# A change to a kernel

A Trainium2 kernel in raw Bass. Each change is traced through the code before it is run; then its result is given, and at the end why.

## The inputs

From the reference program:

~~~python
kernel_name = 'mk_adj_ffn_d1_adj_r2_bff4db'
_drawn_inputs = setup_inputs
def setup_inputs(seed: int=0):
    np.random.seed(seed)
    _w = jnp.asarray
    def _rec_inputs():
        import jax
        import jax.numpy as jnp
        _gk = jax.random.key(seed)
        x = -0.0002928 + 1 * jax.random.normal(jax.random.fold_in(_gk, 1), (64, 128, 128), jnp.float32)
        _w = (1.0 + jnp.arange(128, dtype=jnp.float32)) ** (-0.5)
        _w = _w / _w.mean()
        _pij = jnp.clip(0.03125 * _w[:, None] * _w[None, :], 0.0, 1.0)
        _a = jax.random.uniform(jax.random.fold_in(_gk, 2), (64, 128, 128)) < _pij
        adj = _a.astype(jnp.int32)
        return (x, adj)
    x, adj = _rec_inputs()
    def _L0_gnn_setup():
        import jax, jax.numpy as jnp
        import numpy as np
        ALPHA = 0.2
        NEG_BIG = -9000000000000000.0
        key = jax.random.key(seed)
        k1, k2, k3, k4 = jax.random.split(key, 4)
        B, N, Fin, Fout = (8, 1024, 128, 128)
        h = jax.random.normal(k1, (B, N, Fin), dtype=jnp.float32)
        adj = jax.random.randint(k2, (B, N, N), 0, 2, dtype=jnp.int32)
        gain = 1.414
        limW = gain * np.sqrt(6.0 / (Fin + Fout))
        W = jax.random.uniform(k3, (Fin, Fout), dtype=jnp.float32, minval=-limW, maxval=limW)
        lima = gain * np.sqrt(6.0 / (2 * Fout + 1))
        a = jax.random.uniform(k4, (2 * Fout, 1), dtype=jnp.float32, minval=-lima, maxval=lima)
        return {'h': h, 'adj': adj, 'W': W, 'a': a}
    _L0_gnn_all = _L0_gnn_setup()
    _L0_gnn_in = {k: v for k, v in _L0_gnn_all.items() if k in ('W', 'a')}
    del _L0_gnn_all
    def _L0_ffn_setup():
        import jax, jax.numpy as jnp
        import numpy as np
        D_MODEL = 128
        N_EXPERTS = 16
        HIDDEN = 256
        SCALE = 0.02
        key = jax.random.key(seed)
        ks = jax.random.split(key, 5)
        x = jax.random.normal(ks[0], (4, 4096, D_MODEL), dtype=jnp.float32)
        gate_w = jax.random.normal(ks[1], (D_MODEL, N_EXPERTS), dtype=jnp.float32) * SCALE
        gate_b = jnp.zeros((N_EXPERTS,), dtype=jnp.float32)
        w1 = jax.random.normal(ks[2], (N_EXPERTS, D_MODEL, HIDDEN), dtype=jnp.float32) * SCALE
        w2 = jax.random.normal(ks[3], (N_EXPERTS, D_MODEL, HIDDEN), dtype=jnp.float32) * SCALE
        w3 = jax.random.normal(ks[4], (N_EXPERTS, HIDDEN, D_MODEL), dtype=jnp.float32) * SCALE
        return {'x': x, 'gate_w': gate_w, 'gate_b': gate_b, 'w1': w1, 'w2': w2, 'w3': w3}
    _L0_ffn_all = _L0_ffn_setup()
    _L0_ffn_in = {k: v for k, v in _L0_ffn_all.items() if k in ('gate_w', 'gate_b', 'w1', 'w2', 'w3')}
    del _L0_ffn_all
    return {'x': x, 'adj': adj, 'L0_gnn_W': _L0_gnn_in['W'], 'L0_gnn_a': _L0_gnn_in['a'], 'L0_ffn_gate_w': _L0_ffn_in['gate_w'], 'L0_ffn_gate_b': _L0_ffn_in['gate_b'], 'L0_ffn_w1': _L0_ffn_in['w1'], 'L0_ffn_w2': _L0_ffn_in['w2'], 'L0_ffn_w3': _L0_ffn_in['w3']}
def setup_inputs(seed=0):
    import zlib
    import numpy as np
    out = dict(_drawn_inputs(seed))
    spreads = {'L0_ffn_gate_b': (0.0, 0.8)}
    factors = {'L0_ffn_gate_w': 8.0, 'L0_ffn_w1': 8.0, 'L0_ffn_w2': 8.0, 'L0_ffn_w3': 8.0}
    for name, (base, spread) in spreads.items():
        noise = np.random.default_rng([zlib.crc32(name.encode()), seed]).standard_normal(out[name].shape)
        drawn = base * np.exp(spread * noise) if base else spread * noise
        out[name] = jnp.asarray(drawn.astype(out[name].dtype))
    for name, factor in factors.items():
        out[name] = (out[name] * factor).astype(out[name].dtype)
    return out
~~~

## The kernel

This version passes the check below. Parts that the changes do not touch are left out, as marked.

~~~python
from contextlib import ExitStack
import concourse.bass as bass
from concourse import mybir
F32 = mybir.dt.float32
F32R = mybir.dt.float32r
F16 = mybir.dt.float16
BF16 = mybir.dt.bfloat16
I32 = mybir.dt.int32
U32 = mybir.dt.uint32
ALU = mybir.AluOpType
ACT = mybir.ActivationFunctionType
AX_X = mybir.AxisListType.X
P = 128
EPS = 1e-5
ALPHA = 0.2
NEG_BIG = -9000000000000000.0
def gnn_moe_kernel(nc, x, adj, gnn_w, gnn_a, gate_w, gate_b, w1, w2, w3, out):
    B, N, D = x.shape
    E, _, H = w1.shape
    assert N == P and D == P and H == 2 * P and E == 16
    Q = 4
    GROUPS = B // Q
    A = 4
    TOKENS = B * N
    K = 2
    REGION = TOKENS + P
    assert REGION % P == 0
    NOWHERE = K * TOKENS
    ROW = D + 4
    U = 16
    TILES = -(-(K * TOKENS // P + E - 1) // U) * U
    COUNT_BASE = REGION // P
    rows_dram = nc.dram_tensor("dispatched_rows", [E * REGION + P, ROW], F32).ap()
    result_dram = nc.dram_tensor("expert_results", [K * TOKENS, D], F32).ap()
    ctx = ExitStack()
    with ctx:
        def sb(name, shape, dt):
            return ctx.enter_context(nc.sbuf_tensor(name, shape, dt))
        def sem(name):
            return ctx.enter_context(nc.semaphore(name))
        bank = [ctx.enter_context(nc.psum_tensor(f"bank{i}", [P, 512], F32)) for i in range(8)]
        hT_ps, z_ps, wh_ps, pT_ps, o_ps, h2T_ps, logit_ps, rank_ps = bank
        xT_ps, mlp_ps, gT_ps, y_ps = bank[0:2], bank[2:4], bank[4:6], bank[6:8]
        x_all = sb("x_all", [P, B * D], F32)
        W = 4 * H
        w12_split = sb("w12_split", [P, E * W], F32R)
        w3s = sb("w3s", [P, E * 2 * D], F32)
        ident = sb("ident", [P, P], F32)
        ident_b = sb("ident_b", [P, P], BF16)
        before = sb("before", [P, P], F16)
        ones_h = sb("ones_h", [P, P], F16)
        ones_row = sb("ones_row", [1, P], F32)
        expert_no = sb("expert_no", [P, E], F32)
        dest_all = sb("dest_all", [P, K, B], I32)
# ... lines 55 to 74 left out
        rstd = sb("rstd", [P, 2 * Q], F32)
        shift = sb("shift", [P, 2 * Q], F32)
# ... lines 77 to 88 left out
        pre = sb("pre", [P, Q * D], F32)
        pay = sb("pay", [P, 2, K, Q, ROW], F32)
        h2T = sb("h2T", [P, Q * N], F32)
        logits = sb("logits", [P, Q, E], F32)
        top = sb("top", [P, Q, 8], F32)
        top_i = sb("top_i", [P, Q, 8], U32)
        gap = sb("gap", [P, B], F32)
        chosen = sb("chosen", [P, K, Q, E], F32)
        chosen_h = sb("chosen_h", [P, Q, E], F16)
        group_n = sb("group_n", [P, E], F32)
        count = sb("count", [P, E], F16)
        rank_of = sb("rank_of", [P, K, Q, E], F32)
        pos_f = sb("pos_f", [P, K, Q], F32)
        pos = sb("pos", [P, 2, K, Q], I32)
        gate = sb("gate", [P, K, B], F32)
        exp_gap = sb("exp_gap", [P, B], F32)
# ... lines 105 to 127 left out
        S = 4
# ... lines 129 to 131 left out
        gnn_in = sem("gnn_in")
        gate_in = sem("gate_in")
        adj_in = [sem(f"adj_in{i}") for i in range(A)]
        w12_in = sem("w12_in")
        w3_in = sem("w3_in")
        scattered = [[sem(f"scattered{i}_{k}") for k in range(K)] for i in range(2)]
        filled = sem("filled")
# ... lines 139 to 149 left out
        w12_hi_done = sem("w12_hi_done")
        w12_lo_done = sem("w12_lo_done")
# ... lines 152 to 154 left out
        h_done = sem("h_done")
        hT_done = sem("hT_done")
# ... lines 157 to 173 left out
        logit_done = sem("logit_done")
        chosen_done = sem("chosen_done")
        rank_done = sem("rank_done")
        count_done = sem("count_done")
        pos_done = sem("pos_done")
        ln_done = sem("ln_done")
        rs1_done = sem("rs1_done")
        rs2_done = sem("rs2_done")
        r_done = sem("r_done")
        rstd_done = sem("rstd_done")
        x_stats_done = sem("x_stats_done")
        x2_stats_done = sem("x2_stats_done")
        inv_done = sem("inv_done")
        pre_done = sem("pre_done")
        logit_copied = sem("logit_copied")
        top_done = sem("top_done")
        top_i_done = sem("top_i_done")
        gap_done = sem("gap_done")
        each_chosen = sem("each_chosen")
        group_n_done = sem("group_n_done")
        rank_of_done = sem("rank_of_done")
        pos_f_done = sem("pos_f_done")
        total_done = sem("total_done")
        end_done = sem("end_done")
        tab_step = sem("tab_step")
# ... lines 199 to 216 left out
        def wait(eng, s, value):
            if not isinstance(value, int) or value > 0:
                eng.wait_ge(s, value)
        def wait_apart(eng, *counts):
            if all(isinstance(n, int) for _, n in counts):
                for s, n in counts:
                    wait(eng, s, n)
                return
            counts = [(s, n if isinstance(n, int) else eng.to_reg(n)) for s, n in counts]
            eng.wait_ge(pool_const, 2)
            for s, n in counts:
                wait(eng, s, n)
        def valid(n, end):
            return not isinstance(n, int) or 0 <= n < end
        def iterations(eng, body):
            for it in range(-2, GROUPS + 3):
                body(it, it % 2)
        def tiles(eng, body):
            body(-1, U - 2)
            body(-1, U - 1)
            for j in range(U):
                body(0, j)
            with eng.Fori(1, TILES // U - 1) as trip:
                for j in range(U):
                    body(trip, j)
            for j in range(U):
                body(TILES // U - 1, j)
            for j in range(2):
                body(TILES // U, j)
        def tile_at(trip, j, ahead):
            trip, j = trip + (j + ahead) // U, (j + ahead) % U
            return trip * U + j, trip, j
        def slot_sent(g, slot):
            return 8 * Q * (g - slot)
        def cols(t, g, n=Q * D):
            return t[:, bass.ds(g * n, n)]
        def fill_up(eng, first, end):
            ends = [eng.alloc_register(f"end{e}") for e in range(first, end)]
            eng.wait_ge(end_done, 1)
            eng.reg_load(ends, end_i[0:1, first:end])
            for reg in ends:
                row = eng.snap(reg, donate=True, min_val=0, max_val=E * REGION - P)
                eng.dma_start(rows_dram[bass.ds(row, P), :], zero_rows[:, :]).then_inc(filled, 16)
        block = ctx.enter_context(nc.Block())
        @block.sync
        def _(sp):
            x_v = x.rearrange("b n f -> n b f")
            adj_v = adj.rearrange("b n m -> n b m")
            def load_x(g):
                sp.dma_start(x_all[:, g * Q * D:(g + 1) * Q * D].rearrange("p (q f) -> p q f", q=Q),
                             x_v[:, g * Q:(g + 1) * Q, :]).then_inc(x_in[g % A], 16)
            def load_adj(g):
                wait(sp, mask_done, g - A + 1)
                sp.dma_start(adj_s[:, g % A, :].rearrange("p (q m) -> p q m", q=Q),
                             adj_v[:, g * Q:(g + 1) * Q, :]).then_inc(adj_in[g % A], 16)
            def load_weights(e):
                for k, w in enumerate((w1, w2)):
                    sp.dma_start(w12_split[:, e * W + (2 + k) * H:e * W + (3 + k) * H].bitcast(F32),
                                 w[e, :, :]).then_inc(w12_in, 16)
                sp.dma_start(w3s[:, e * (2 * D):(e + 1) * (2 * D)].rearrange("p (c d) -> p c d", c=2),
                             w3[e, :, :].rearrange("(c p) d -> p c d", c=2)).then_inc(w3_in, 16)
            load_x(0)
            sp.dma_start(gw[:, :], gnn_w).then_inc(gnn_in, 16)
            sp.dma_start(a_col[:, :], gnn_a.rearrange("(k f) o -> f (k o)", k=2),
                         allow_slow_non_contiguous=True).then_inc(gnn_in, 16)
            load_adj(0)
            load_x(1)
# ... lines 284 to 302 left out
            def first_row(trip, j):
                return sp.value_load(table_r[j:j + 1, bass.ds(trip, 1)], min_val=0, max_val=E * REGION)
            def load_rows(first, trip, j):
                wait(sp, y_out[j], trip * 16)
                sp.dma_start(rows[:, j, :], rows_dram[bass.ds(first, P), :]).then_inc(rows_in[j], 16)
            AHEAD = 3
# ... lines 309 to 321 left out
            def load_res(g, s):
                wait(sp, sum_done, g - S + 1)
                for k in range(K):
                    sp.dma_start(res[:, s, k, :].rearrange("p (q d) -> p q d", q=Q),
                                 res_v[:, k, bass.ds(g * Q, Q), :]).then_inc(res_in[s][k], 16)
            for s in range(S):
                load_res(s, s)
# ... lines 329 to 333 left out
        def _(pool):
            nc.gpsimd.memset(ident[:, :], 0.0)
            nc.gpsimd.memset(ones_h[:, :], 1.0)
            nc.gpsimd.memset(before[:, :], 1.0).then_inc(pool_const, 1)
            pool.wait_ge(pool_const, 1)
            nc.gpsimd.affine_select(out=ident[:, :], in_=ident[:, :], compare_op=ALU.not_equal, fill=1.0,
                                    base=0, pattern=[[-1, P]], channel_multiplier=1)
            nc.gpsimd.affine_select(out=before[:, :], in_=before[:, :], compare_op=ALU.is_gt, fill=0.0,
                                    base=0, pattern=[[1, P]], channel_multiplier=-1)
            nc.gpsimd.iota(expert_no[:, :], [[1, E]], base=0, channel_multiplier=0,
                           allow_small_or_imprecise_dtypes=True)
            nc.gpsimd.iota(tile_no[:, :], [[1, U]], base=0, channel_multiplier=U,
                           allow_small_or_imprecise_dtypes=True)
            nc.gpsimd.iota(dest_all[:, :, :], [[TOKENS, K], [N, B]], base=0, channel_multiplier=1)
            nc.gpsimd.iota(count[:, :], [[COUNT_BASE, E]], base=0, channel_multiplier=0,
                           allow_small_or_imprecise_dtypes=True).then_inc(pool_const, 1)
            def scatter(g, slot):
                wait_apart(pool, (pos_done, g + 1),
                           (pay1_done, g + 1))
                for k in range(K):
                    for q in range(Q):
                        nc.gpsimd.indirect_dma_start(
                            out=rows_dram, out_offset=bass.IndirectOffsetOnAxis(
                                ap=pos[:, slot, k, q:q + 1].bitcast(U32), axis=0),
                            in_=pay[:, slot, k, q, :], in_offset=None,
                        ).then_inc(scattered[slot][k], 16)
            with pool.Fori(0, GROUPS // 2) as pair:
                scatter(pair * 2, 0)
                scatter(pair * 2 + 1, 1)
            def send_y(trip, j):
                wait_apart(pool, (y_copied, trip * U + (j + 1)))
                nc.gpsimd.indirect_dma_start(
                    out=result_dram, out_offset=bass.IndirectOffsetOnAxis(
                        ap=rows[:, j, D:D + 1].bitcast(U32), axis=0),
                    in_=y[:, j, :], in_offset=None, bounds_check=NOWHERE - 1, oob_is_err=False,
                ).then_inc(y_out[j], 16)
            with pool.Fori(0, TILES // U) as trip:
                for j in range(U):
                    send_y(trip, j)
            with pool.Fori(0, GROUPS // S) as trip:
                for s in range(S):
                    g = trip * S + s
                    pool.wait_ge(gated[0], g + 1)
                    nc.gpsimd.tensor_tensor(cols(x_all, g), cols(x_all, g), res[:, s, 0, :], ALU.add)\
                        .then_inc(first_added, 1)
        @block.tensor
        def _(pe):
            pe.wait_ge(pool_const, 2)
            pe.wait_ge(gnn_in, 32)
            nc.tensor.transpose(hT_ps[:, 0:P], gw[:, :], ident[:, :]).then_inc(gwT_done, 1)
            pe.wait_ge(gwT_copied, 1)
            pe.wait_ge(a_spread, 1)
            for k in range(2):
                last = nc.tensor.matmul(z_ps[:, k * P:(k + 1) * P], gwT[:, :], a_rep[:, k, :], start=True, stop=True)
            last.then_inc(wa_done, 1)
            pe.wait_ge(wa_copied, 1)
            def body(it, s):
                g = it
                if valid(g, GROUPS):
                    pe.wait_ge(h_done, g + 1)
                    wait(pe, hT_copied, g)
                    for q in range(Q):
                        last = nc.tensor.transpose(hT_ps[:, q * N:(q + 1) * N], h[:, q * D:(q + 1) * D], ident[:, :])
                    last.then_inc(hT_done, 1)
                g = it - 2
                if valid(g, GROUPS):
# ... lines 400 to 427 left out
                if valid(g, GROUPS):
# ... lines 429 to 432 left out
                    nc.tensor.matmul(z_ps[:, :], ident_b[:, :], mask[:, s, :], start=False, stop=True,
                                     skip_group_check=True).then_inc(z_done, 1)
                g = it - 3
                if valid(g, GROUPS):
                    if isinstance(g, int) and g == 0:
                        pe.wait_ge(gate_in, 16 * (1 + Q))
                    pe.wait_ge(h2T_copied, g + 1)
                    wait(pe, logit_copied, g)
                    nc.tensor.matmul(logit_ps[:, 0:Q * E], ones_row[:, :], bias_row[:, :, :], start=True, stop=False,
                                     skip_group_check=True)
                    for q in range(Q):
# ... lines 444 to 452 left out
                    last.then_inc(wh_done, 1)
                g = it - 3
                if valid(g, GROUPS):
                    pe.wait_ge(chosen_done, g + 1)
                    wait(pe, count_done, g)
                    wait(pe, rank_of_done, g)
                    nc.tensor.matmul(rank_ps[:, 0:Q * E], before[:, :], chosen_h[:, :, :], start=True, stop=False,
                                     skip_group_check=True)
                    nc.tensor.matmul(rank_ps[:, 0:Q * E], ones_h[:, :], count[:, :].unsqueeze(1).to_broadcast([P, Q, E]),
                                     start=False, stop=False, skip_group_check=True)
                    for r in range(1, Q):
                        last = nc.tensor.matmul(rank_ps[:, r * E:Q * E], ones_h[:, :], chosen_h[:, 0:Q - r, :],
                                                start=False, stop=(r == Q - 1), skip_group_check=True)
                    last.then_inc(rank_done, 1)
            iterations(pe, body)
            pe.wait_ge(count_done, GROUPS)
            pe.wait_ge(pos_done, GROUPS)
            nc.tensor.matmul(rank_ps[:, 0:E], ones_h[:, :], count[:, :], start=True, stop=True).then_inc(total_done, 1)
            pe.wait_ge(tab_done, 1)
            for k in range(2):
                last = nc.tensor.transpose(logit_ps[0:U, k * P:(k + 1) * P], tab3[:, k, :], ident[:, :])
            last.then_inc(tabT_done, 1)
            pe.wait_ge(table_done, 1)
            pe.wait_ge(w12_lo_done, E)
            pe.wait_ge(w3_in, 16 * E)
            expert_reg = [pe.alloc_register(f"expert{j}") for j in range(U)]
            expert = {}
            def load_expert(trip, j):
                pe.reg_load(expert_reg[j], table_e[j:j + 1, bass.ds(trip, 1)])
            def read_expert(j):
                expert[j] = pe.snap(expert_reg[j], min_val=0, max_val=E - 1)
            load_expert(0, 0)
            def tile(trip, j):
                n, tr, m = tile_at(trip, j, 2)
                if valid(n, TILES):
                    pe.wait_ge(rows_in[m], tr * 16 + 16)
                    nc.tensor.transpose(xT_ps[m % 2][:, 0:P], rows[:, m, 0:D], ident[:, :]).then_inc(xT_done, 1)
                n, tr, m = tile_at(trip, j, -2)
                if valid(n, TILES):
                    if j < 3:
                        read_expert(m)
                    w = w3s[:, bass.ds(expert[m] * (2 * D), 2 * D)]
                    pe.wait_ge(hidT_copied, n + 1)
                    wait(pe, y_copied, n - 1)
                    for c in range(2):
                        last = nc.tensor.matmul(y_ps[m % 2][:, 0:D], hidT[:, m % 2, c * P:(c + 1) * P],
                                                w[:, c * D:(c + 1) * D], start=(c == 0), stop=(c == 1))
                    last.then_inc(y_done, 1)
                n, tr, m = tile_at(trip, j, -1)
                if valid(n, TILES):
                    pe.wait_ge(hid_done, n + 1)
                    for c in range(2):
                        last = nc.tensor.transpose(gT_ps[m % 2][:, c * P:(c + 1) * P],
                                                   hid[:, m % 2, c * P:(c + 1) * P], ident[:, :])
                    last.then_inc(hidT_done, 1)
                n, tr, m = tile_at(trip, j, 1)
                if valid(n, TILES):
                    read_expert(m)
                    w = w12_split[:, bass.ds(expert[m] * W, W)]
                    pe.wait_ge(xT_lo_done, n + 1)
                    for k, (rows_part, w_part) in enumerate(((xT_hi, 0), (xT_lo, 0), (xT_hi, 2 * H))):
                        last = nc.tensor.matmul(mlp_ps[m % 2][:, :], rows_part[:, m % 2, :], w[:, w_part:w_part + 2 * H],
                                                start=(k == 0), stop=(k == 2))
                    last.then_inc(mlp_done, 1)
                n, tr, m = tile_at(trip, j, 2)
                if valid(n, TILES) and not (isinstance(n, int) and n == 0):
                    load_expert(tr, m)
            tiles(pe, tile)
        @block.scalar
        def _(act):
# ... lines 523 to 527 left out
            def body(it, s):
                g = it
                if valid(g, GROUPS):
                    act.wait_ge(hT_done, g + 1)
                    wait(act, wh_done, g)
                    nc.scalar.activation(hT[:, :], hT_ps[:, :], ACT.Copy).then_inc(hT_copied, 1)
                g = it - 1
                if valid(g, GROUPS):
                    act.wait_ge(e_done, g + 1)
                    wait(act, pT_done, g)
                    for q in range(Q):
                        last = nc.scalar.activation(prob[:, q * N:(q + 1) * N], neg_e[:, q * N:(q + 1) * N], ACT.Exp,
                                                    bias=neg_max[:, 1 - s, q:q + 1], scale=-1.0,
                                                    accum_out=row_sum[:, 1 - s, q:q + 1])
                    last.then_inc(prob_done, 1)
                g = it - 2
                if valid(g, GROUPS):
                    act.wait_ge(v_done, g + 1)
                    wait(act, x2_done, g)
                    nc.scalar.activation(exp_v[:, :], v1m[:, :], ACT.Exp, bias=ones_e[:, 0:1]).then_inc(exp_done, 1)
                g = it - 3
                if valid(g, GROUPS):
                    act.wait_ge(h2T_done, g + 1)
                    wait(act, logit_done, g)
                    nc.scalar.activation(h2T[:, :], h2T_ps[:, :], ACT.Copy).then_inc(h2T_copied, 1)
                g = it - 1
                if valid(g, GROUPS):
                    act.wait_ge(pT_done, g + 1)
                    wait(act, o_done, g)
                    nc.scalar.activation(probT[:, :], pT_ps[:, :], ACT.Copy).then_inc(pT_copied, 1)
                g = it
                if valid(g, GROUPS):
                    act.wait_ge(z_done, g + 1)
                    wait(act, e_done, g)
                    nc.scalar.activation(relu_z[:, :], z_ps[:, :], ACT.Relu, scale=1 / ALPHA - 1).then_inc(relu_done, 1)
                if valid(it + 2, GROUPS) or valid(it - 2, GROUPS):
                    act.wait_ge(stats_done, it + 3)
                    nc.scalar.activation(lnv[:, :], mv[:, :, 1], ACT.Ln, bias=eps_col[:, 0:1]).then_inc(ln_done, 1)
                    act.wait_ge(ln_done, it + 3)
                    nc.scalar.activation(rs0[:, :], lnv[:, :], ACT.Exp, scale=-0.5).then_inc(rs_done, 1)
                g = it
                if valid(g, GROUPS):
                    act.wait_ge(wh_done, g + 1)
                    wait(act, o_done, g - 1)
                    nc.scalar.activation(wh[:, s, :], wh_ps[:, :], ACT.Copy, bias=-1.0).then_inc(wh_copied, 1)
                g = it - 2
                if valid(g, GROUPS):
                    counts = [(rstd_done, g + 5)]
                    if not isinstance(g, int) or g >= 2:
                        counts += [(scattered[s][0], slot_sent(g, s))]
                    wait_apart(act, *counts)
                    for q in range(Q):
                        last = nc.scalar.activation(pay[:, s, 0, q, 0:D], x_all[:, bass.ds(g * (Q * D) + q * D, D)],
                                                    ACT.Identity, bias=shift[:, q:q + 1], scale=rstd[:, q:q + 1])
                    last.then_inc(pay0_done, 1)
            iterations(act, body)
            act.wait_ge(w12_in, 32 * E)
            for e in range(E):
                nc.scalar.activation(w12_split[:, e * W:e * W + 2 * H],
                                     w12_split[:, e * W + 2 * H:(e + 1) * W].bitcast(F32), ACT.Copy).then_inc(w12_hi_done, 1)
            act.wait_ge(gap_done, GROUPS)
            nc.scalar.activation(exp_gap[:, :], gap[:, :], ACT.Exp).then_inc(gap_exp, 1)
            fill_up(act, E // 2, E)
            nc.scalar.preload_act_table_set("silu_and_others")
            def tile(trip, j):
                n, tr, m = tile_at(trip, j, 0)
                if valid(n, TILES):
                    act.wait_ge(mlp_done, n + 1)
                    wait(act, hid_done, n - 1)
                    nc.scalar.activation(silu[:, m % 2, :], mlp_ps[m % 2][:, 0:H], ACT.Silu).then_inc(silu_done, 1)
                n, tr, m = tile_at(trip, j, 2)
                if valid(n, TILES):
                    act.wait_ge(xT_done, n + 1)
                    wait(act, mlp_done, n - 1)
                    nc.scalar.activation(xT_hi[:, m % 2, :], xT_ps[m % 2][:, 0:P], ACT.Copy).then_inc(xT_hi_done, 1)
                n, tr, m = tile_at(trip, j, -2)
                if valid(n, TILES):
                    act.wait_ge(y_done, n + 1)
                    wait(act, y_out[m], tr * 16)
                    nc.scalar.activation(y[:, m, :], y_ps[m % 2][:, 0:D], ACT.Copy).then_inc(y_copied, 1)
# ... lines 608 to 614 left out
        def _(dve):
# ... lines 616 to 629 left out
            def body(it, s):
# ... lines 631 to 644 left out
                if valid(m, GROUPS):
                    dve.wait_ge(adj_in[m % A], m // A * 16 + 16)
                    wait(dve, z_done, m - 1)
                    nc.vector.tensor_scalar(mask[:, 1 - s, :], adj_s[:, m % A, :], 0, NEG_BIG, ALU.is_le, ALU.mult)\
                        .then_inc(mask_done, 1)
                    dve.wait_ge(rstd_done, m + 1)
                    wait(dve, hT_done, m)
                    for q in range(Q):
                        last = nc.vector.tensor_scalar(h[:, q * D:(q + 1) * D],
                                                       x_all[:, m * (Q * D) + q * D:m * (Q * D) + (q + 1) * D],
                                                       rstd[:, Q + q:Q + q + 1], shift[:, Q + q:Q + q + 1],
                                                       ALU.mult, ALU.add)
                    last.then_inc(h_done, 1)
                if valid(g, GROUPS):
                    dve.wait_ge(v_done, g + 1)
                    nc.vector.scalar_tensor_tensor(pre[:, :], v1m[:, :], -1.0, xg, ALU.max, ALU.add).then_inc(pre_done, 1)
                g = it - 3
                if valid(g, GROUPS):
# ... lines 663 to 700 left out
                g = it - 3
                if valid(g, GROUPS):
                    dve.wait_ge(logit_done, g + 1)
                    nc.vector.tensor_copy(logits[:, :, :], logit_ps[:, 0:Q * E]).then_inc(logit_copied, 1)
                    wait_apart(dve, (logit_copied, g + 1))
                    for q in range(Q):
                        last = nc.vector.max(top[:, q, :], logits[:, q, :])
                    last.then_inc(top_done, 1)
                    wait_apart(dve, (top_done, g + 1))
                    for q in range(Q):
                        last = nc.vector.max_index(top_i[:, q, :], top[:, q, :], logits[:, q, :])
                    last.then_inc(top_i_done, 1)
                if newton:
                    dve.wait_ge(rs_done, it + 3)
                    nc.vector.scalar_tensor_tensor(rs1[:, :], mv[:, :, 1], EPS, rs0[:, :], ALU.add, ALU.mult)\
                        .then_inc(rs1_done, 1)
                if valid(g, GROUPS):
                    dve.wait_ge(top_i_done, g + 1)
                    nc.vector.tensor_tensor(
                        chosen[:, :, :, :],
# ... lines 721 to 730 left out
                if newton:
                    dve.wait_ge(rs2_done, it + 3)
                    wait(dve, pay0_done, it - 2)
                    if valid(it + 1, GROUPS):
                        wait(dve, h_done, it + 2)
                    nc.vector.scalar_tensor_tensor(rstd[:, :], rs2[:, :], 1.5, rs0[:, :], ALU.add, ALU.mult)\
                        .then_inc(r_done, 1)
                if valid(g, GROUPS):
                    dve.wait_ge(each_chosen, g + 1)
                    wait(dve, rank_done, g)
                    nc.vector.tensor_tensor(chosen_h[:, :, :], chosen[:, 0, :, :], chosen[:, 1, :, :], ALU.add)\
                        .then_inc(chosen_done, 1)
                if newton:
                    dve.wait_ge(r_done, it + 3)
                    nc.vector.scalar_tensor_tensor(shift[:, :], mv[:, :, 0], -1.0, rstd[:, :], ALU.mult, ALU.mult)\
                        .then_inc(rstd_done, 1)
                if valid(g, GROUPS):
                    dve.wait_ge(chosen_done, g + 1)
                    nc.vector.tensor_reduce(group_n[:, :], chosen_h[:, :, :].rearrange("p q e -> p e q"),
                                            AX_X, ALU.add).then_inc(group_n_done, 1)
                g = it
                if valid(g, GROUPS):
                    wait_apart(dve, (relu_done, g + 1),
# ... lines 754 to 756 left out
                            neg_e[:, q * N:(q + 1) * N], z_ps[:, q * N:(q + 1) * N], relu_z[:, q * N:(q + 1) * N],
                            -ALPHA, 3.0e38, ALU.add, ALU.min, neg_max[:, s, q:q + 1])
                    last.then_inc(e_done, 1)
                g = it - 3
                if valid(g, GROUPS):
                    dve.wait_ge(rank_done, g + 1)
                    nc.vector.tensor_tensor(
                        rank_of[:, :, :, :],
                        rank_ps[:, 0:Q * E].rearrange("p (q e) -> p q e", q=Q).unsqueeze(1).to_broadcast([P, K, Q, E]),
                        chosen[:, :, :, :], ALU.mult).then_inc(rank_of_done, 1)
                    dve.wait_ge(group_n_done, g + 1)
                    nc.vector.tensor_tensor(count[:, :], count[:, :], group_n[:, :], ALU.add).then_inc(count_done, 1)
                    dve.wait_ge(rank_of_done, g + 1)
                    nc.vector.tensor_reduce(pos_f[:, :, :], rank_of[:, :, :, :], AX_X, ALU.add).then_inc(pos_f_done, 1)
                    dve.wait_ge(pos_f_done, g + 1)
                    nc.vector.tensor_copy(pos[:, 1 - s, :, :], pos_f[:, :, :]).then_inc(pos_done, 1)
            iterations(dve, body)
            dve.wait_ge(total_done, 1)
            nc.vector.tensor_copy(end_i[:, :], rank_ps[:, 0:E]).then_inc(end_done, 1)
            nc.vector.scalar_tensor_tensor(cnt_i[:, :], rank_ps[:, 0:E], float(P - 1), region_no[:, :],
                                           ALU.add, ALU.subtract).then_inc(tab_step, 1)
            dve.wait_ge(tab_step, 1)
            nc.vector.tensor_scalar(ntile_i[:, :], cnt_i[:, :], 7, None, ALU.arith_shift_right).then_inc(tab_step, 1)
# ... lines 780 to 802 left out
            nc.vector.tensor_copy(table_e[:, :], logit_ps[0:U, 0:P])
            nc.vector.tensor_copy(table_r[:, :], logit_ps[0:U, P:2 * P]).then_inc(table_done, 1)
            dve.wait_ge(gap_exp, 1)
            nc.vector.tensor_scalar(gden[:, :], exp_gap[:, :], 1.0, None, ALU.add).then_inc(gate_step, 1)
            dve.wait_ge(gate_step, 1)
            nc.vector.reciprocal(gate[:, 0, :], gden[:, :]).then_inc(gate_step, 1)
            dve.wait_ge(gate_step, 2)
            nc.vector.tensor_tensor(gate[:, 1, :], exp_gap[:, :], gate[:, 0, :], ALU.mult).then_inc(gate_step, 1)
            for e in range(E):
                dve.wait_ge(w12_hi_done, e + 1)
                lo = w12_split[:, e * W + 2 * H:(e + 1) * W]
                nc.vector.tensor_tensor(lo, lo.bitcast(F32), w12_split[:, e * W:e * W + 2 * H].bitcast(F32),
                                        ALU.subtract).then_inc(w12_lo_done, 1)
            def tile(trip, j):
                n, tr, m = tile_at(trip, j, 0)
                if valid(n, TILES):
                    dve.wait_ge(silu_done, n + 1)
                    wait(dve, hidT_done, n - 1)
                    nc.vector.tensor_tensor(hid[:, m % 2, :], silu[:, m % 2, :], mlp_ps[m % 2][:, H:2 * H], ALU.mult)\
                        .then_inc(hid_done, 1)
                n, tr, m = tile_at(trip, j, -1)
                if valid(n, TILES):
                    dve.wait_ge(hidT_done, n + 1)
                    wait(dve, y_done, n - 1)
                    nc.vector.tensor_copy(hidT[:, m % 2, :], gT_ps[m % 2][:, 0:H]).then_inc(hidT_copied, 1)
                n, tr, m = tile_at(trip, j, 2)
                if valid(n, TILES):
                    dve.wait_ge(xT_hi_done, n + 1)
                    nc.vector.tensor_tensor(xT_lo[:, m % 2, :], xT_ps[m % 2][:, 0:P], xT_hi[:, m % 2, :].bitcast(F32),
                                            ALU.subtract).then_inc(xT_lo_done, 1)
            tiles(dve, tile)
            dve.wait_ge(gate_step, 3)
            def gate_result(trip, s, k):
                dve.wait_ge(res_in[s][k], trip * 16 + 16)
                r = res[:, s, k, :].rearrange("p (q d) -> p q d", q=Q)
                nc.vector.tensor_tensor(r, r, gate[:, k, bass.ds((trip * S + s) * Q, Q)].unsqueeze(2).to_broadcast([P, Q, D]),
                                        ALU.mult).then_inc(gated[k], 1)
            def add_second(g, s):
                dve.wait_ge(first_added, g + 1)
                dve.wait_ge(gated[1], g + 1)
                nc.vector.tensor_tensor(cols(x_all, g), cols(x_all, g), res[:, s, 1, :], ALU.add).then_inc(sum_done, 1)
# ... lines 844 to 854 left out
_INS = ["x", "adj", "L0_gnn_W", "L0_gnn_a", "L0_ffn_gate_w", "L0_ffn_gate_b", "L0_ffn_w1", "L0_ffn_w2", "L0_ffn_w3"]
def kernel(**inputs):
# ... lines 857 to 861 left out
    for name in _INS:
        a = np.ascontiguousarray(inputs[name])
        arrays[f"in_{name}"] = a
        args.append(nc.dram_tensor(f"in_{name}", a.shape, mybir.dt.from_np(a.dtype), kind="ExternalInput").ap())
    x = arrays["in_x"]
    args.append(nc.dram_tensor("out", x.shape, mybir.dt.from_np(x.dtype), kind="ExternalOutput").ap())
# ... lines 868 to 871 left out
~~~

## The check

Each version is built for the chip and then run in the instruction-level simulator with its race detector on. The run must end, and the outputs must be finite and agree with the reference within bounds. A version can fail by a data race, a semaphore race, a deadlock, NaN or inf, wrong values, a read of memory that it has not written, or a refusal by the build. The simulator fills memory that was never written with NaN and refuses most reads of bytes that still belong to an earlier tile.

## Change 1, to the kernel above

~~~diff
--- before.py
+++ after.py
@@ -21,6 +21,7 @@
     Q = 4
     GROUPS = B // Q
     A = 4
+    H_EARLY = 3
     TOKENS = B * N
     K = 2
     REGION = TOKENS + P
@@ -48,6 +49,7 @@
         ident = sb("ident", [P, P], F32)
         ident_b = sb("ident_b", [P, P], BF16)
         before = sb("before", [P, P], F16)
+        after = sb("after", [P, P], F16)
         ones_h = sb("ones_h", [P, P], F16)
         ones_row = sb("ones_row", [1, P], F32)
         expert_no = sb("expert_no", [P, E], F32)
@@ -89,16 +91,13 @@
         pre = sb("pre", [P, Q * D], F32)
         pay = sb("pay", [P, 2, K, Q, ROW], F32)
         h2T = sb("h2T", [P, Q * N], F32)
-        logits = sb("logits", [P, Q, E], F32)
         top = sb("top", [P, Q, 8], F32)
         top_i = sb("top_i", [P, Q, 8], U32)
         gap = sb("gap", [P, B], F32)
         chosen = sb("chosen", [P, K, Q, E], F32)
-        chosen_h = sb("chosen_h", [P, Q, E], F16)
-        group_n = sb("group_n", [P, E], F32)
+        chosen_h = sb("chosen_h", [P, 2, Q, E], F16)
         count = sb("count", [P, E], F16)
         rank_of = sb("rank_of", [P, K, Q, E], F32)
-        pos_f = sb("pos_f", [P, K, Q], F32)
         pos = sb("pos", [P, 2, K, Q], I32)
         gate = sb("gate", [P, K, B], F32)
         exp_gap = sb("exp_gap", [P, B], F32)
@@ -132,7 +131,7 @@
         gnn_in = sem("gnn_in")
         gate_in = sem("gate_in")
         adj_in = [sem(f"adj_in{i}") for i in range(A)]
-        w12_in = sem("w12_in")
+        w12_in = [sem(f"w12_in{e}") for e in range(E)]
         w3_in = sem("w3_in")
         scattered = [[sem(f"scattered{i}_{k}") for k in range(K)] for i in range(2)]
         filled = sem("filled")
@@ -174,7 +173,6 @@
         logit_done = sem("logit_done")
         chosen_done = sem("chosen_done")
         rank_done = sem("rank_done")
-        count_done = sem("count_done")
         pos_done = sem("pos_done")
         ln_done = sem("ln_done")
         rs1_done = sem("rs1_done")
@@ -185,14 +183,11 @@
         x2_stats_done = sem("x2_stats_done")
         inv_done = sem("inv_done")
         pre_done = sem("pre_done")
-        logit_copied = sem("logit_copied")
         top_done = sem("top_done")
         top_i_done = sem("top_i_done")
         gap_done = sem("gap_done")
         each_chosen = sem("each_chosen")
-        group_n_done = sem("group_n_done")
         rank_of_done = sem("rank_of_done")
-        pos_f_done = sem("pos_f_done")
         total_done = sem("total_done")
         end_done = sem("end_done")
         tab_step = sem("tab_step")
@@ -272,7 +267,7 @@
             def load_weights(e):
                 for k, w in enumerate((w1, w2)):
                     sp.dma_start(w12_split[:, e * W + (2 + k) * H:e * W + (3 + k) * H].bitcast(F32),
-                                 w[e, :, :]).then_inc(w12_in, 16)
+                                 w[e, :, :]).then_inc(w12_in[e], 16)
                 sp.dma_start(w3s[:, e * (2 * D):(e + 1) * (2 * D)].rearrange("p (c d) -> p c d", c=2),
                              w3[e, :, :].rearrange("(c p) d -> p c d", c=2)).then_inc(w3_in, 16)
             load_x(0)
@@ -334,12 +329,15 @@
         def _(pool):
             nc.gpsimd.memset(ident[:, :], 0.0)
             nc.gpsimd.memset(ones_h[:, :], 1.0)
+            nc.gpsimd.memset(after[:, :], 1.0)
             nc.gpsimd.memset(before[:, :], 1.0).then_inc(pool_const, 1)
             pool.wait_ge(pool_const, 1)
             nc.gpsimd.affine_select(out=ident[:, :], in_=ident[:, :], compare_op=ALU.not_equal, fill=1.0,
                                     base=0, pattern=[[-1, P]], channel_multiplier=1)
             nc.gpsimd.affine_select(out=before[:, :], in_=before[:, :], compare_op=ALU.is_gt, fill=0.0,
                                     base=0, pattern=[[1, P]], channel_multiplier=-1)
+            nc.gpsimd.affine_select(out=after[:, :], in_=after[:, :], compare_op=ALU.is_ge, fill=0.0,
+                                    base=0, pattern=[[-1, P]], channel_multiplier=1)
             nc.gpsimd.iota(expert_no[:, :], [[1, E]], base=0, channel_multiplier=0,
                            allow_small_or_imprecise_dtypes=True)
             nc.gpsimd.iota(tile_no[:, :], [[1, U]], base=0, channel_multiplier=U,
@@ -387,6 +385,14 @@
                 last = nc.tensor.matmul(z_ps[:, k * P:(k + 1) * P], gwT[:, :], a_rep[:, k, :], start=True, stop=True)
             last.then_inc(wa_done, 1)
             pe.wait_ge(wa_copied, 1)
+            def rest_of_group(g):
+                pe.wait_ge(rank_of_done, g + 1)
+                last = nc.tensor.matmul(rank_ps[:, 0:Q * E], after[:, :], chosen_h[:, g % 2, :, :], start=False, stop=False,
+                                        skip_group_check=True)
+                for r in range(1, Q):
+                    last = nc.tensor.matmul(rank_ps[:, 0:(Q - r) * E], ones_h[:, :], chosen_h[:, g % 2, r:Q, :],
+                                            start=False, stop=(r == Q - 1), skip_group_check=True)
+                return last
             def body(it, s):
                 g = it
                 if valid(g, GROUPS):
@@ -437,7 +443,7 @@
                     if isinstance(g, int) and g == 0:
                         pe.wait_ge(gate_in, 16 * (1 + Q))
                     pe.wait_ge(h2T_copied, g + 1)
-                    wait(pe, logit_copied, g)
+                    wait(pe, top_i_done, g)
                     nc.tensor.matmul(logit_ps[:, 0:Q * E], ones_row[:, :], bias_row[:, :, :], start=True, stop=False,
                                      skip_group_check=True)
                     for q in range(Q):
@@ -453,21 +459,21 @@
                     last.then_inc(wh_done, 1)
                 g = it - 3
                 if valid(g, GROUPS):
+                    if g == 0:
+                        nc.tensor.matmul(rank_ps[:, 0:Q * E], ones_h[:, :],
+                                         count[:, :].unsqueeze(1).to_broadcast([P, Q, E]),
+                                         start=True, stop=False, skip_group_check=True)
+                    else:
+                        rest_of_group(g - 1)
                     pe.wait_ge(chosen_done, g + 1)
-                    wait(pe, count_done, g)
-                    wait(pe, rank_of_done, g)
-                    nc.tensor.matmul(rank_ps[:, 0:Q * E], before[:, :], chosen_h[:, :, :], start=True, stop=False,
+                    nc.tensor.matmul(rank_ps[:, 0:Q * E], before[:, :], chosen_h[:, g % 2, :, :], start=False, stop=False,
                                      skip_group_check=True)
-                    nc.tensor.matmul(rank_ps[:, 0:Q * E], ones_h[:, :], count[:, :].unsqueeze(1).to_broadcast([P, Q, E]),
-                                     start=False, stop=False, skip_group_check=True)
                     for r in range(1, Q):
-                        last = nc.tensor.matmul(rank_ps[:, r * E:Q * E], ones_h[:, :], chosen_h[:, 0:Q - r, :],
+                        last = nc.tensor.matmul(rank_ps[:, r * E:Q * E], ones_h[:, :], chosen_h[:, g % 2, 0:Q - r, :],
                                                 start=False, stop=(r == Q - 1), skip_group_check=True)
                     last.then_inc(rank_done, 1)
             iterations(pe, body)
-            pe.wait_ge(count_done, GROUPS)
-            pe.wait_ge(pos_done, GROUPS)
-            nc.tensor.matmul(rank_ps[:, 0:E], ones_h[:, :], count[:, :], start=True, stop=True).then_inc(total_done, 1)
+            rest_of_group(GROUPS - 1).then_inc(total_done, 1)
             pe.wait_ge(tab_done, 1)
             for k in range(2):
                 last = nc.tensor.transpose(logit_ps[0:U, k * P:(k + 1) * P], tab3[:, k, :], ident[:, :])
@@ -550,6 +556,15 @@
                     act.wait_ge(h2T_done, g + 1)
                     wait(act, logit_done, g)
                     nc.scalar.activation(h2T[:, :], h2T_ps[:, :], ACT.Copy).then_inc(h2T_copied, 1)
+                g = it + 1
+                if H_EARLY <= g < GROUPS:
+                    wait_apart(act, (rstd_done, g + 1),
+                               (hT_done, g))
+                    for q in range(Q):
+                        last = nc.scalar.activation(h[:, q * D:(q + 1) * D], x_all[:, bass.ds(g * (Q * D) + q * D, D)],
+                                                    ACT.Identity, bias=shift[:, Q + q:Q + q + 1],
+                                                    scale=rstd[:, Q + q:Q + q + 1])
+                    last.then_inc(h_done, 1)
                 g = it - 1
                 if valid(g, GROUPS):
                     act.wait_ge(pT_done, g + 1)
@@ -565,6 +580,11 @@
                     nc.scalar.activation(lnv[:, :], mv[:, :, 1], ACT.Ln, bias=eps_col[:, 0:1]).then_inc(ln_done, 1)
                     act.wait_ge(ln_done, it + 3)
                     nc.scalar.activation(rs0[:, :], lnv[:, :], ACT.Exp, scale=-0.5).then_inc(rs_done, 1)
+                e = it - 3
+                if valid(e, E):
+                    act.wait_ge(w12_in[e], 32)
+                    nc.scalar.activation(w12_split[:, e * W:e * W + 2 * H],
+                                         w12_split[:, e * W + 2 * H:(e + 1) * W].bitcast(F32), ACT.Copy).then_inc(w12_hi_done, 1)
                 g = it
                 if valid(g, GROUPS):
                     act.wait_ge(wh_done, g + 1)
@@ -581,10 +601,6 @@
                                                     ACT.Identity, bias=shift[:, q:q + 1], scale=rstd[:, q:q + 1])
                     last.then_inc(pay0_done, 1)
             iterations(act, body)
-            act.wait_ge(w12_in, 32 * E)
-            for e in range(E):
-                nc.scalar.activation(w12_split[:, e * W:e * W + 2 * H],
-                                     w12_split[:, e * W + 2 * H:(e + 1) * W].bitcast(F32), ACT.Copy).then_inc(w12_hi_done, 1)
             act.wait_ge(gap_done, GROUPS)
             nc.scalar.activation(exp_gap[:, :], gap[:, :], ACT.Exp).then_inc(gap_exp, 1)
             fill_up(act, E // 2, E)
@@ -647,14 +663,16 @@
                     wait(dve, z_done, m - 1)
                     nc.vector.tensor_scalar(mask[:, 1 - s, :], adj_s[:, m % A, :], 0, NEG_BIG, ALU.is_le, ALU.mult)\
                         .then_inc(mask_done, 1)
-                    dve.wait_ge(rstd_done, m + 1)
-                    wait(dve, hT_done, m)
-                    for q in range(Q):
+                    if m < H_EARLY:
+                        dve.wait_ge(rstd_done, m + 1)
+                        wait(dve, hT_done, m)
+                    for q in range(Q if m < H_EARLY else 0):
                         last = nc.vector.tensor_scalar(h[:, q * D:(q + 1) * D],
                                                        x_all[:, m * (Q * D) + q * D:m * (Q * D) + (q + 1) * D],
                                                        rstd[:, Q + q:Q + q + 1], shift[:, Q + q:Q + q + 1],
                                                        ALU.mult, ALU.add)
-                    last.then_inc(h_done, 1)
+                    if m < H_EARLY:
+                        last.then_inc(h_done, 1)
                 if valid(g, GROUPS):
                     dve.wait_ge(v_done, g + 1)
                     nc.vector.scalar_tensor_tensor(pre[:, :], v1m[:, :], -1.0, xg, ALU.max, ALU.add).then_inc(pre_done, 1)
@@ -701,14 +719,12 @@
                 g = it - 3
                 if valid(g, GROUPS):
                     dve.wait_ge(logit_done, g + 1)
-                    nc.vector.tensor_copy(logits[:, :, :], logit_ps[:, 0:Q * E]).then_inc(logit_copied, 1)
-                    wait_apart(dve, (logit_copied, g + 1))
-                    for q in range(Q):
-                        last = nc.vector.max(top[:, q, :], logits[:, q, :])
+                    for q in range(Q):
+                        last = nc.vector.max(top[:, q, :], logit_ps[:, q * E:(q + 1) * E])
                     last.then_inc(top_done, 1)
                     wait_apart(dve, (top_done, g + 1))
                     for q in range(Q):
-                        last = nc.vector.max_index(top_i[:, q, :], top[:, q, :], logits[:, q, :])
+                        last = nc.vector.max_index(top_i[:, q, :], top[:, q, :], logit_ps[:, q * E:(q + 1) * E])
                     last.then_inc(top_i_done, 1)
                 if newton:
                     dve.wait_ge(rs_done, it + 3)
@@ -738,16 +754,12 @@
                 if valid(g, GROUPS):
                     dve.wait_ge(each_chosen, g + 1)
                     wait(dve, rank_done, g)
-                    nc.vector.tensor_tensor(chosen_h[:, :, :], chosen[:, 0, :, :], chosen[:, 1, :, :], ALU.add)\
+                    nc.vector.tensor_tensor(chosen_h[:, g % 2, :, :], chosen[:, 0, :, :], chosen[:, 1, :, :], ALU.add)\
                         .then_inc(chosen_done, 1)
                 if newton:
                     dve.wait_ge(r_done, it + 3)
                     nc.vector.scalar_tensor_tensor(shift[:, :], mv[:, :, 0], -1.0, rstd[:, :], ALU.mult, ALU.mult)\
                         .then_inc(rstd_done, 1)
-                if valid(g, GROUPS):
-                    dve.wait_ge(chosen_done, g + 1)
-                    nc.vector.tensor_reduce(group_n[:, :], chosen_h[:, :, :].rearrange("p q e -> p e q"),
-                                            AX_X, ALU.add).then_inc(group_n_done, 1)
                 g = it
                 if valid(g, GROUPS):
                     wait_apart(dve, (relu_done, g + 1),
@@ -757,6 +769,12 @@
                             neg_e[:, q * N:(q + 1) * N], z_ps[:, q * N:(q + 1) * N], relu_z[:, q * N:(q + 1) * N],
                             -ALPHA, 3.0e38, ALU.add, ALU.min, neg_max[:, s, q:q + 1])
                     last.then_inc(e_done, 1)
+                e = it - 3
+                if valid(e, E):
+                    dve.wait_ge(w12_hi_done, e + 1)
+                    lo = w12_split[:, e * W + 2 * H:(e + 1) * W]
+                    nc.vector.tensor_tensor(lo, lo.bitcast(F32), w12_split[:, e * W:e * W + 2 * H].bitcast(F32),
+                                            ALU.subtract).then_inc(w12_lo_done, 1)
                 g = it - 3
                 if valid(g, GROUPS):
                     dve.wait_ge(rank_done, g + 1)
@@ -764,12 +782,8 @@
                         rank_of[:, :, :, :],
                         rank_ps[:, 0:Q * E].rearrange("p (q e) -> p q e", q=Q).unsqueeze(1).to_broadcast([P, K, Q, E]),
                         chosen[:, :, :, :], ALU.mult).then_inc(rank_of_done, 1)
-                    dve.wait_ge(group_n_done, g + 1)
-                    nc.vector.tensor_tensor(count[:, :], count[:, :], group_n[:, :], ALU.add).then_inc(count_done, 1)
                     dve.wait_ge(rank_of_done, g + 1)
-                    nc.vector.tensor_reduce(pos_f[:, :, :], rank_of[:, :, :, :], AX_X, ALU.add).then_inc(pos_f_done, 1)
-                    dve.wait_ge(pos_f_done, g + 1)
-                    nc.vector.tensor_copy(pos[:, 1 - s, :, :], pos_f[:, :, :]).then_inc(pos_done, 1)
+                    nc.vector.tensor_reduce(pos[:, 1 - s, :, :], rank_of[:, :, :, :], AX_X, ALU.max).then_inc(pos_done, 1)
             iterations(dve, body)
             dve.wait_ge(total_done, 1)
             nc.vector.tensor_copy(end_i[:, :], rank_ps[:, 0:E]).then_inc(end_done, 1)
@@ -808,11 +822,6 @@
             nc.vector.reciprocal(gate[:, 0, :], gden[:, :]).then_inc(gate_step, 1)
             dve.wait_ge(gate_step, 2)
             nc.vector.tensor_tensor(gate[:, 1, :], exp_gap[:, :], gate[:, 0, :], ALU.mult).then_inc(gate_step, 1)
-            for e in range(E):
-                dve.wait_ge(w12_hi_done, e + 1)
-                lo = w12_split[:, e * W + 2 * H:(e + 1) * W]
-                nc.vector.tensor_tensor(lo, lo.bitcast(F32), w12_split[:, e * W:e * W + 2 * H].bitcast(F32),
-                                        ALU.subtract).then_inc(w12_lo_done, 1)
             def tile(trip, j):
                 n, tr, m = tile_at(trip, j, 0)
                 if valid(n, TILES):
~~~

### Trace

1. The diff in order.
- `H_EARLY = 3`; new SBUF `after` [P, P] F16.
- `logits`, `group_n`, `pos_f` go; `chosen_h` becomes [P, 2, Q, E].
- `w12_in` becomes 16 semaphores; `count_done`, `logit_copied`, `group_n_done`, `pos_f_done` go.
- SP `load_weights`: increments `w12_in[e]`.
- Pool: memset and affine_select for `after`.
- PE: `rest_of_group`; logit matmul waits `top_i_done`; `rank_ps` (bank 7) accumulates across groups; new total.
- ACT: `h` for groups 3 to 15; `w12` high part moved into the iterations.
- DVE: `h` only for m < 3; `max` and `max_index` read `logit_ps`; `chosen_h[:, g % 2]`; count and `group_n` removed; `w12` low part moved in; `pos` comes from a max reduce.

2. Constants. `before` keeps 1 where i - p > 0, so output row i sums p < i. `after` keeps 1 where p - i >= 0, so output row i sums p >= i. Together they cover every p exactly once. The memset of `after` precedes the memset of `before` that raises `pool_const` to 1, and its affine_select precedes the last iota, which raises it to 2. Could a Q7 core read another core's rows? Each core selects on its own partitions, so no. PE waits `pool_const` 2 at its start, before the first read of `after`.

3. Rank arithmetic. TOKENS = 8192, REGION = 8320, COUNT_BASE = 65. `count` holds 65e, at most 975, exact in F16. At g = 0, `ones_h` times `count` puts 128 * 65e = 8320e into all four q blocks with start=True. Then `before` adds earlier partitions, and r = 1..3 adds `chosen_h` blocks 0..Q-r-1 to blocks r..3. Block 2 therefore gets blocks 1 and 0, as a rank requires.
`rest_of_group(0)` adds p >= i of each block, then for r = 1, columns 0:48 get blocks 1..3, r = 2 columns 0:32 get 2..3, r = 3 columns 0:16 get block 3. Block 2 now holds 2 (both halves), 0, 1 and 3: the whole group. Every block equals base plus the group's total, the correct start for g = 1. At the end columns 0:E hold the region end, which is what `end_i` and `cnt_i` expect. The largest value is about 133120, exact in fp32.

4. Accumulation bits. Is any start=True issued into bank 7 between g = 0 and the total? The printed rank code has none after the `count` matmul, which sets the bits on columns 0:64. The Trainium skill's PSUM page says that a matmul without first_mm adds where the bit is set, that last_mm has no effect, and that a synchronised read in the middle of a group is allowed. The other tenant, `y_ps[1]`, belongs to the tile phase after `total_done` and `table_done`.

5. Bank 7 between PE and DVE. DVE reads after `dve.wait_ge(rank_done, g + 1)`; PE writes next in `rest_of_group(g)` after `pe.wait_ge(rank_of_done, g + 1)`. For g = 15 the final call waits `rank_of_done` 16. DVE's `end_i` read waits `total_done`. No collision remains.

6. `chosen_h` slots. DVE writing group g into g % 2 waits `rank_done` g, the last rank matmul of group g-1. `rest_of_group(g - 2)`, which reads the same slot, is issued before it: for g = 2, rest(0) precedes rank(1), whose increment gives `rank_done` 2. The Trainium skill's tensor engine page states that matmuls complete in program order, so slot 0 is free. At g = 15 the slot's older reader is rest(13), before rank(14). The final rest(15) reads slot 1, and nobody writes it again.

7. Removed DVE waits. With `logit_copied` gone, what guards `logit_ps`? `max` and `max_index` both wait on `logit_done` g+1 or later, and PE's next write waits `top_i_done` g, which follows both reads. `max` to `max_index` keeps `top_done`. FIND_INDEX_8 takes a PSUM input with `top` in SBUF, within the one-PSUM-input rule. The later transposes into `logit_ps` wait `tab_done`, past every iteration.

8. `pos`. `rank_of` is rank times a one-hot, all values nonnegative, so max equals the old sum, including rank 0 of expert 0. The result is an integer, exact into I32 in SBUF. Would a low-precision check object? This is a max, not an accumulation. `rank_of_done` g+1 orders the read. Overwriting slot g % 2 needs scatter g-2: DVE waits `pay0_done` it-2 = g+1 before `rstd`, and ACT's pay0 of group g waited `slot_sent` on `scattered[s][0]`. The pay1 guard for k = 1 is in omitted lines, but `pos` is still written after it. The next `rank_of` write comes after DVE waits on later own increments such as `top_done`, so the reduce has read.

9. `h` on ACT. At it = 2, g = 3: waits `rstd_done` 4 (iteration 1 yields it+3 = 4) and `hT_done` 3, so groups 0..2 are transposed. Can DVE overwrite `rstd` first? Its iteration 2 write waits `h_done` it+2 = 4, exactly ACT's increment; `shift` follows through `r_done`. At it = 14, g = 15 gives `h_done` 16. At it = 15, g = 16 fails the range.
Two engines raise `h_done`: DVE for 1 to 3, ACT from 4. ACT's first increment follows `hT_done` 3, which follows PE's wait for `h_done` 3, so the increments are ordered. `x_all` of that group was loaded before its statistics, and `rstd_done` carries that order.

10. Cycle through `h`? ACT's new block sits after the h2T copy, which the same iteration's logits already need before DVE reaches Newton. Its waits are met by DVE iteration it-1 and by PE transposes that need `h_done` it+1 and `hT_copied` it, which ACT raised in iteration it-1. DVE therefore gets `h_done` it+2 without ACT needing DVE's Newton result.

11. `w12`. e = it - 3 runs 0..15 for it 3..18, and `iterations` ends at GROUPS + 2 = 18, so all 16 are done. `w12_in[e]` gets 16 + 16, and ACT waits the full 32. DVE writes the low part after `w12_hi_done` e+1, so ACT's read of F32 weights is over. ACT reaches that block after relu and `ln`, both of which DVE has fed before the low part in the same iteration. PE waits `w12_lo_done` 16.

12. Does SP issue the weights in time? The calls are in omitted lines 284 to 302. Were all weights behind `load_adj(15)`, which waits `mask_done` 12 (DVE iteration 10), ACT at it = 3 would block for ever. A per-expert `load_weights(e)` with 16 experts beside 16 groups suggests interleaving, for which weights e arrive about when `mask_done` is e - 3, ahead of it = e + 3. The printed lines do not settle it.

13. Space and semaphores. `after` +256 bytes, `chosen_h` +128, `logits` -256, `group_n` -64, `pos_f` -32: net +32 bytes. Fifteen semaphores come and four go. Printed arrays and singles stay under the 256 on the core, of which some are reserved.

14. Weighing. No printed access is left unordered, and the rank algebra closes. The riskiest new access is ACT's write of `h` and read of `rstd`, closed by `wait(dve, h_done, it + 2)` and `(hT_done, g)`. The remaining risk is the unseen place of the weight loads, a possible deadlock, then the builder's view of the integer max reduce. The forecast is a pass.

Verdict before the run: it passes the check (chance of passing: 84 in 100).

### Result

The version passed the check. It also gave the right result on a Trainium2 chip.

## Why change 1 passed

A near version failed with a semaphore race:

~~~text
SemaphoreRace: Activation (I-4691) waits for semaphore $110 w12_in >= 384, which can be met by SP (I-136) (incremented it to 368), SP (I-137) (incremented it to 384) and also by SP (I-148) (incremented it to 496), SP (I-149) (incremented it to 512): on hardware the wait may pass after either.
~~~

From that version to this one:

~~~diff
--- before.py
+++ after.py
@@ -132,5 +132,5 @@
         gate_in = sem("gate_in")
         adj_in = [sem(f"adj_in{i}") for i in range(A)]
-        w12_in = sem("w12_in")
+        w12_in = [sem(f"w12_in{e}") for e in range(E)]
         w3_in = sem("w3_in")
         scattered = [[sem(f"scattered{i}_{k}") for k in range(K)] for i in range(2)]
@@ -268,5 +268,5 @@
                 for k, w in enumerate((w1, w2)):
                     sp.dma_start(w12_split[:, e * W + (2 + k) * H:e * W + (3 + k) * H].bitcast(F32),
-                                 w[e, :, :]).then_inc(w12_in, 16)
+                                 w[e, :, :]).then_inc(w12_in[e], 16)
                 sp.dma_start(w3s[:, e * (2 * D):(e + 1) * (2 * D)].rearrange("p (c d) -> p c d", c=2),
                              w3[e, :, :].rearrange("(c p) d -> p c d", c=2)).then_inc(w3_in, 16)
@@ -583,5 +583,5 @@
                 e = it - 3
                 if valid(e, E):
-                    act.wait_ge(w12_in, 32 * E if e == E - 1 else 32 * (e + 1))
+                    act.wait_ge(w12_in[e], 32)
                     nc.scalar.activation(w12_split[:, e * W:e * W + 2 * H],
                                          w12_split[:, e * W + 2 * H:(e + 1) * W].bitcast(F32), ACT.Copy).then_inc(w12_hi_done, 1)
~~~

The easiest place to break was the split of `w12_split` moved into the iterations. The old code waited once for `32 * E` = 512, the total of all 32 loads of `w1` and `w2`, so a shared `w12_in` could not be met early. Now ACT needs expert e's two loads while later experts' loads may be in flight.

The near version kept one semaphore and waited `32 * (e + 1)`. Its message shows the fault at 384 = 32 * 12, so e = 11: I-136 and I-137 bring the count to 368 and 384, but I-148 and I-149, which bring it to 496 and 512, can also meet the wait. By those values they are likely the loads of expert 15.

The rule is in the Trainium skill's DMA page: DMAs in flight together on one semaphore can fill a count before an earlier one has landed.

`w12_in = [sem(f"w12_in{e}") for e in range(E)]`, `.then_inc(w12_in[e], 16)` and `act.wait_ge(w12_in[e], 32)` prevent this. Each semaphore receives 16 + 16, and only its full total is awaited, so no other load can stand in.

`w12_hi_done` and `w12_lo_done` then order the two halves. Bank 7 is handed over by `rank_done` and `rank_of_done`.

The trace in hindsight. The forecast was right. Step 11 decided it: `w12_in[e]` gets 16 + 16 and ACT waits the full 32. It never asked why a shared count would fail, and step 14 ranked `h` as the riskiest access.

Step 8, "DVE waits `pay0_done` it-2 = g+1", is false for g = 15. ACT raises `rs_done` only up to it = 17 (20 times), so the `newton` block, which waits it+3, cannot run at it = 18; the last such wait is for 15. What covers slot 1 there is not printed.

Step 12 guessed at left-out lines. The ids 136, 137 and 148, 149 are 12 apart, which fits four experts of three loads issued back to back, not interleaved with `load_adj` there. The pass settles its deadlock doubt, and that the builder accepts the integer max reduce.

To carry over. When one wait for all loads is split into a wait per item, check that each increment of its semaphore which a wait does not count is ordered after that wait or after the increments that the wait counts.
